# A change to a kernel

A Trainium2 kernel in raw Bass. Each change is traced through the code before it is run; then its result is given, and at the end why.

## The inputs

From the reference program:

~~~python
kernel_name = 'mk_conv_seq_d2_conv_nhwc384_r2_1a9451'
~~~

The reference program's inputs, by name, type and shape:

~~~text
x: float32 [8, 32, 32, 192]
L0_conv_w1: float32 [32, 17, 8, 24, 24, 2]
L0_conv_b1: float32 [32, 17, 8, 24, 2]
L0_conv_norm1_w: float32 [192]
L0_conv_norm1_b: float32 [192]
L0_conv_norm2_w: float32 [192]
L0_conv_norm2_b: float32 [192]
L0_conv_mlp_w1: float32 [192, 768]
L0_conv_mlp_b1: float32 [768]
L0_conv_mlp_w2: float32 [768, 192]
L0_conv_mlp_b2: float32 [192]
L1_conv_norm1_scale: float32 [192]
L1_conv_norm1_bias: float32 [192]
L1_conv_Wu: float32 [192, 192]
L1_conv_bu: float32 [192]
L1_conv_Wg: float32 [192, 192]
L1_conv_bg: float32 [192]
L1_conv_A: float32 [192, 192]
L1_conv_norm2_scale: float32 [192]
L1_conv_norm2_bias: float32 [192]
L1_conv_mlp_w1: float32 [192, 768]
L1_conv_mlp_b1: float32 [768]
L1_conv_mlp_w2: float32 [768, 192]
L1_conv_mlp_b2: float32 [192]
~~~

## The kernel

This version passes the check below. Parts that the changes do not touch are left out, as marked.

~~~python
import itertools
from contextlib import ExitStack
import numpy as np
import concourse.bass as bass
from concourse import mybir
F32 = mybir.dt.float32
F32R = mybir.dt.float32r
ALU = mybir.AluOpType
ACT = mybir.ActivationFunctionType
P = 128
B, H, W, C = 8, 32, 32, 192
WF = W // 2 + 1
NB, BS = 8, 24
HID = 4 * C
TOK = B * H * W
NT = TOK // P
TPB = NT // B
HH = P // W
HALF = C // 2
NH = NB // 2
NG = WF // 2
GT = 4
# ... lines 23 to 25 left out
MT = HID // P
C1 = C - P
STEPS = 8
RING = 4
EPS0, EPS1 = 1e-5, 1e-6
def dft_tables():
    h = np.arange(H)
    th = 2 * np.pi * np.outer(h, h) / H
    co, si = np.cos(th) / np.sqrt(H), np.sin(th) / np.sqrt(H)
    fw, iw = np.zeros((W, W)), np.zeros((W, W))
    for k in range(W // 2):
        fw[:, 2 * k] = co[:, k]
        iw[2 * k, :] = co[k] * (1 if k == 0 else 2)
        if k:
            fw[:, 2 * k + 1] = -si[:, k]
            iw[2 * k + 1, :] = -2 * si[k]
    fw[:, 1], iw[1, :] = co[:, W // 2], co[W // 2]
# ... lines 43 to 69 stand in the diff
        s[HALF + n, 1, n] = 1
    s = s.reshape(HALF + NH, -1)
    s[0:HALF, 0:NH] = np.kron(np.eye(NH), np.ones((BS, 1)))
    return s.astype(np.float32)
def passed(eng, sem, value):
    if not isinstance(value, int) or value > 0:
        eng.wait_ge(sem, value)
def words(tile_):
    return itertools.cycle([tile_[:, k:k + 1] for k in range(tile_.shape[1])])
def held(nc, dve, scratch, sem, value):
    passed(dve, sem, value)
# ... lines 81 to 88 left out
class Shared:
    def __init__(self, nc, ctx, t):
        sb = lambda name, shape, dt=F32: ctx.enter_context(nc.sbuf_tensor(name, shape, dt))
        self.nc, self.t = nc, t
        self.X = sb("X", [P, NT, C])
        self.mv = sb("mv", [P, NT, 2])
        self.ident = sb("ident", [P, P])
        self.inv_w = sb("inv_w", [P, P])
        self.tables = sb("tables", [P, 3])
        self.sem = lambda name: ctx.enter_context(nc.semaphore(name))
        self.columns = {}
# ... lines 100 to 115 left out
    def load_vectors(self, eng):
        t, n = self.t, 0
        loads = [(self.ident[:, :], t["ident"]), (self.inv_w[:, :], t["inv_w"])]
        for name, tile_ in self.columns.items():
            col = lambda a, b: t[name][a:b].rearrange("(c o) -> c o", o=1)
# ... lines 121 to 129 left out
        sb = lambda name, shape, dt=F32: ctx.enter_context(self.nc.sbuf_tensor(name, shape, dt))
# ... lines 131 to 147 left out
    def scan_loads(self):
# ... lines 149 to 152 left out
        loads += [(raw[:, A01_LOWER.start:A01_UPPER.stop], ws["A"][0:P, P:C])]
        for rows, order, diagonal in ((slice(0, C1), "UG", 0), (slice(C1, P), "GU", 1)):
            at = A11.start + C1 * diagonal
            loads += [(raw[rows, at:at + C1], ws["A"][P:C, P:C])]
            loads += [(raw[rows, UG11[diagonal].start + C1 * n:UG11[diagonal].start + C1 * (n + 1)], ws[k][P:C, P:C])
                      for n, k in enumerate(order)]
        loads += [(raw[:, UG01[0].start + C1 * n:UG01[0].start + C1 * (n + 1)], ws[k][0:P, P:C])
                  for n, k in enumerate("UGU")]
        return loads
    def scan_splits(self):
        cuts = [slice(0, SCAN_W // 2), slice(SCAN_W // 2, SCAN_W)]
        return [(self.raw[:, cut], self.wh[:, cut], self.wl[:, cut]) for cut in cuts]
W00, W10 = ({w: slice(2 * P * n + P * k, 2 * P * n + P * (k + 1)) for n, w in enumerate("UGA")} for k in range(2))
A01_UPPER, A01_LOWER = slice(6 * P, 7 * P), slice(6 * P + C1, 7 * P + C1)
A11 = slice(7 * P + C1, 8 * P + C1)
UG01 = [slice(8 * P + C1 * (k + 1), 9 * P + C1 * (k + 1)) for k in range(2)]
UG11 = [slice((9 + k) * P + 2 * C1, (10 + k) * P + 2 * C1) for k in range(2)]
SCAN_W = UG11[1].stop
def build(nc, t, out):
    with ExitStack() as ctx:
        sh = Shared(nc, ctx, t)
        F1 = nc.dram_tensor("rows_spectrum", [P, TPB, B * C], F32, kind="Internal").ap()
# ... lines 175 to 177 left out
        mlp(nc, t, sh, "L0_conv_", "norm2_w", "norm2_b", ACT.Gelu, EPS0, sh.XS, None)
        gated_scan(nc, t, sh)
        mlp(nc, t, sh, "L1_conv_", "norm2_scale", "norm2_bias", ACT.Gelu_apprx_tanh, EPS1, None, out)
def fourier(nc, t, sh, XS, F1):
    X = sh.X
    with ExitStack() as ctx:
        def sb(name, shape, dt=F32):
            return ctx.enter_context(nc.sbuf_tensor(name, shape, dt))
# ... lines 186 to 194 stand in the diff
        gm = sb("gm", [HALF, 2, NH])
        ngm = sb("ngm", [HALF, 2, NH])
        dc = sb("dc", [HALF, 2, NH])
        st = sb("st", [P, TPB, 6])
        mvb = [sb(f"mvb{s}", [P, TPB, 2]) for s in range(2)]
        scratch = words(sb("scratch", [P, 16]))
        sd, rs, shift = ([sb(f"{n}{s}", [P, TPB]) for s in range(2)] for n in ("sd", "rs", "shift"))
        XT = 3
        slab = [XS[:, B * k:B * (k + 1), :] for k in range(XT + 4)]
        xt, xn, d1 = slab[0:XT], slab[XT:XT + 2], slab[XT + 2:XT + 4]
        Wt = [X[0:HALF + NH, NT // RING * r:NT // RING * (r + 1), :].rearrange("p a c -> p (a c)").rearrange(
            "p (k h o r) -> p k h o r", k=2, h=H, o=BS) for r in range(RING)]
        spectrum = [sb("spectrum0", [P, 3 * NH * B * 2 * H]), sh.spectrum]
        S = [spectrum[k][0:HALF + NH, :].rearrange("p (a n b f) -> p a n b f", a=3, n=NH, b=B) for k in range(2)]
        d2 = [sb(f"d2{k}", [P, B, C]) for k in range(2)]
        Y = [sb(f"Y{k}", [P, NH * B, 2, H // 2]) for k in range(2)]
        Z = [sb(f"Z{k}", [P, B, 2, NH, H]) for k in range(2)]
        Zn = sb("Zn", [P, B, NH, H])
        d3 = [sb(f"d3{k}", [P, B * C]) for k in range(2)]
        ps = ctx.enter_context(nc.psum_tensor("psF", [P, 8, 512], F32))
# ... lines 215 to 221 left out
        w_in = [sem(f"w_in{r}") for r in range(RING)]
        hdft, spread_v, spread_a, shifted = sem("hdft"), sem("spread_v"), sem("spread_a"), sem("shifted")
        mixed, relu, turned, inv_done, d3_v, d3_a = (sem(n) for n in ("mixed", "relu", "turned", "inv_done", "d3_v", "d3_a"))
        x_v = t["x"].rearrange("b (t hh) w c -> t (hh w) b c", hh=HH)
        f1_r = F1.rearrange("(g j) t x -> g (j t) x", g=NG)
        w_v = t["L0_conv_w1"].rearrange("h k (s n) i o r -> s k (n i) h (o r)", s=2)
        b_v = t["L0_conv_b1"].rearrange("h k (s n) o r -> s k n h (o r)", s=2)
        units = [(0, 0), (0, 1), None] + [(g, s) for g in range(1, NG) for s in range(2)]
# ... lines 230 to 242 stand in the diff
            eng.dma_start(XS[g:P:NG, B * k:B * (k + 1), :].rearrange("p b c -> p (b c)"),
                          d3[g % 2][k:P:TPB, :]).then_inc(sh.last_in[k] if g == NG - 1 else sh.rows_in[g % 2], 16)
        block = ctx.enter_context(nc.Block())
        @block.sync
        def _(sp):
            sp.dma_start(fwd_w[:, :], t["fwd_w"]).then_inc(row_table, 16)
            with nc.allow_non_contiguous_dma(reason="vectors as columns"):
                for s in range(2):
                    for dst, name in ((gamma, "L0_conv_norm1_w"), (beta, "L0_conv_norm1_b")):
                        sp.dma_start(dst[:, s:s + 1], t[name].rearrange("(s c o) -> s c o", s=2, o=1)[s]).then_inc(columns_in, 16)
                sp.dma_start(mask[:, :], t["block_ones"][0:HALF, 0:NH]).then_inc(columns_in, 16)
            for k in range(2):
                sp.dma_start(spectrum[k][HALF:HALF + NH, :], t["block_ones"][HALF:HALF + NH, :]).then_inc(ones_in, 16)
            def load_piece(u, i):
                r, k, rows = u % RING, i % 2, slice(H // 4 * (i // 2), H // 4 * (i // 2 + 1))
                s, at = (k, WF - 1) if units[u] is None else (units[u][1], 2 * units[u][0] + k)
                into = Wt[r][:, k].rearrange("p h o r -> p h (o r)")
                sp.dma_start(into[0:HALF, rows], w_v[s, at][:, rows]).then_inc(w_in[r], 16)
                if i < 2:
                    sp.dma_start(into[HALF:HALF + NH], b_v[s, at]).then_inc(w_in[r], 16)
            for i in range(STEP):
                sp.wait_ge(d1_done, 2 * TPB + 2 * i)
                load_piece(0, i)
            sp.wait_ge(d2_in[1], 16)
            for i in range(STEP):
                load_piece(1, i)
            for u in range(2, UNITS):
                for i in range(STEP):
                    sp.wait_ge(mixed, STEP * (u - 2) + i + 1)
                    load_piece(u, i)
            def again(u, half):
                r = u % RING
                sp.dma_start(X[:, B * (2 * r + half):B * (2 * r + half + 1), :], x_v[2 * r + half]).then_inc(sh.x_back[r], 16)
            for n, (u, half) in enumerate(itertools.product((UNITS - 4, UNITS - 3), range(2))):
                sp.wait_ge(mixed, STEP * (UNITS - 2) + 2 * n + 1)
                again(u, half)
# ... lines 279 to 286 stand in the diff
        def _(pool):
            def load(k):
                if k >= XT:
                    pool.wait_ge(normed, TPB // 2 * (k - XT + 1))
                    pool.wait_ge(normed_a, TPB // 2 * (k - XT + 1))
                pool.dma_start(xt[k % XT], x_v[k]).then_inc(x_in[k % XT], 16)
            for k in range(XT):
                load(k)
            for k in range(TPB):
                if k + XT < TPB:
                    load(k + XT)
                pool.wait_ge(d1_done, 4 * (k + 1))
# ... lines 299 to 306 stand in the diff
        @block.scalar
        def _(act):
            act.dma_start(fwd_h[:, :], t["fwd_h"]).then_inc(consts, 16)
            act.dma_start(fwd_h0[:, :], t["fwd_h0"]).then_inc(consts, 16)
            act.dma_start(inv_h[:, :], t["inv_h"]).then_inc(consts, 16)
            def root(k):
                act.wait_ge(eps_in, k + 1)
                nc.scalar.activation(sd[k % 2][:, :], mvb[k % 2][:, :, 1], ACT.Sqrt).then_inc(rooted, 1)
            def normalise(k):
                s = k % 2
                act.wait_ge(recip, 2 * k + 2)
                passed(act, rows_done, 4 * (k - 1))
                for b in range(B // 2, B):
                    nc.scalar.activation(xn[s][:, b, :], xt[k % XT][:, b, :], ACT.Identity, bias=shift[s][:, b:b + 1],
                                         scale=rs[s][:, b:b + 1]).then_inc(normed_a, 1)
            def rows_out(k):
                s = k % 2
                for q in range(4):
                    act.wait_ge(rows_done, 4 * k + q + 1)
                    if q == 0:
                        passed(act, f1_out[s], 16 * (k // 2))
                    nc.scalar.activation(d1[s][:, 2 * q:2 * q + 2, :],
                                         ps[:, 4 * s + q, 0:2 * C].rearrange("p (t c) -> p t c", t=2),
                                         ACT.Copy).then_inc(d1_done, 1)
# ... lines 331 to 334 left out
                    root(k + 1)
                rows_out(k)
            def spectrum_rows(g):
                act.dma_start(d2[g % 2][:, :, :].rearrange("p b c -> p (b c)"), f1_r[g]).then_inc(d2_in[g % 2], 16)
            for s in range(2):
                act.wait_ge(f1_out[s], 16 * TPB // 2)
            for g in range(2):
# ... lines 342 to 356 stand in the diff
                for q in range(2):
                    act.wait_ge(mixed, STEP * u + STEP // 2 * (q + 1))
                    nc.scalar.activation(
# ... lines 360 to 370 stand in the diff
                rectify(u)
                if u + 2 < UNITS:
                    spread(u + 2)
                    for g in range(NG - 2):
                        if u + 2 == last_of[g]:
                            spectrum_rows(g + 2)
                for g in range(NG):
                    if u == last_of[g] + 1:
                        inverse_out(g, 0)
                    elif u == last_of[g] + 2:
# ... lines 381 to 388 stand in the diff
        def _(dve):
            nc.vector.memset(ps[:, 0:4, :].rearrange("p q x -> p (q x)"), 0.0).then_inc(cleared, 1)
            def measure(k):
                s = k % 2
                dve.wait_ge(x_in[k % XT], 16 * (k // XT + 1))
                held(nc, dve, scratch, aggr, TPB * k)
                for b in range(B):
                    nc.vector.bn_stats(st[:, b, :], xt[k % XT][:, b, :]).then_inc(stats, 1)
                passed(dve, normed, TPB // 2 * (k - 1))
                held(nc, dve, scratch, normed_a, TPB // 2 * (k - 1))
                held(nc, dve, scratch, stats, TPB * (k + 1))
                for b in range(B):
# ... lines 401 to 403 left out
            def scales(k):
# ... lines 405 to 408 left out
                nc.vector.scalar_tensor_tensor(shift[s][:, :], mvb[s][:, :, 0], -1.0, rs[s][:, :], ALU.mult,
                                               ALU.mult).then_inc(recip, 1)
            def normalise(k):
                s = k % 2
                passed(dve, rows_done, 4 * (k - 1))
                for b in range(B // 2):
                    nc.vector.tensor_scalar(xn[s][:, b, :], xt[k % XT][:, b, :], mvb[s][:, b, 0:1], rs[s][:, b:b + 1],
                                            ALU.subtract, ALU.mult).then_inc(normed, 1)
# ... lines 417 to 421 left out
                normalise(k)
            dve.wait_ge(columns_in, 16 * 5)
            for s in range(2):
                nc.vector.tensor_scalar(gm[:, s, :], mask[:, :], gamma[:, s:s + 1], None, ALU.mult).then_inc(masked, 1)
                nc.vector.tensor_scalar(dc[:, s, :], mask[:, :], beta[:, s:s + 1], float(np.sqrt(H * W)), ALU.mult,
                                        ALU.mult).then_inc(masked, 1)
            dve.wait_ge(masked, 4)
# ... lines 429 to 446 stand in the diff
            def turn(u):
                dve.wait_ge(relu, 2 * (u + 1))
                if units[u] is None:
# ... lines 450 to 465 stand in the diff
                turn(u)
                if u + 2 < UNITS:
                    spread(u + 2)
                for g in range(NG):
                    if u == last_of[g] + 1:
                        inverse_out(g, 0)
                    elif u == last_of[g] + 2:
                        inverse_out(g, 1)
            for half in range(2):
                inverse_out(NG - 1, half)
        @block.tensor
        def _(pe):
            pe.wait_ge(row_table, 16)
            pe.wait_ge(cleared, 1)
            for k in range(TPB):
                s = k % 2
                for q in range(4):
                    pe.wait_ge(normed if q < 2 else normed_a, TPB // 2 * k + 2 * (q % 2) + 2)
                    if q == 0:
                        passed(pe, d1_done, 4 * (k - 1))
                    pe.matmul(ps[:, 4 * s + q, 0:2 * C], fwd_w[:, :],
                              xn[s][:, 2 * q:2 * q + 2, :].rearrange("p t c -> p (t c)"),
                              start=True, stop=True).then_inc(rows_done, 1)
            def spread_done(u):
                pe.wait_ge(spread_v, spread_by["v"][u])
                pe.wait_ge(spread_a, spread_by["a"][u])
            def columns(u):
                g = 0 if units[u] is None else units[u][0]
# ... lines 494 to 511 stand in the diff
                spread_done(u)
                if u == 0:
                    pe.wait_ge(ones_in, 32)
                for hl in range(H // 2):
                    q, col = hl // 8, 2 * NH * B * (hl % 8)
                    if hl % 8 == 0 and u >= 2:
                        pe.wait_ge(relu, 2 * (u - 2) + q + 1)
                    for part in range(2):
                        for j in range(4):
                            k, h = j // 2, H // 2 * (j % 2) + hl
                            mm = pe.matmul(ps[H * j:H * j + BS, 2 * (u % 2) + q, col:col + 2 * NH * B],
                                           Wt[r][:, k, h, :, part],
                                           S[u % 2][:, 1 - part:3 - part, :, :, k * H + h].rearrange("p a n b -> p (a n b)"),
                                           start=(part == 0), stop=(part == 1), skip_group_check=True)
                    if hl % 2 == 1:
                        mm.then_inc(mixed, 1)
            def inverse(g, half):
# ... lines 529 to 547 stand in the diff
            columns(1)
            for u in range(UNITS):
                products(u)
                if u + 2 < UNITS:
                    columns(u + 2)
                for g in range(NG):
                    if u == last_of[g] + 1:
                        inverse(g, 0)
                    elif u == last_of[g] + 2:
                        inverse(g, 1)
            for half in range(2):
                inverse(NG - 1, half)
def inverse_rows(nc, t, sh, XS):
    mv = sh.mv
    with ExitStack() as ctx:
        def sb(name, shape, dt=F32):
            return ctx.enter_context(nc.sbuf_tensor(name, shape, dt))
        def sem(name):
            return ctx.enter_context(nc.semaphore(name))
        inv_w = sh.inv_w
# ... lines 568 to 571 left out
        ps = ctx.enter_context(nc.psum_tensor("psI", [P, 8, 512], F32))
# ... lines 573 to 575 left out
        x_v = t["x"].rearrange("b (t hh) w c -> t (hh w) b c", hh=HH)
        block = ctx.enter_context(nc.Block())
        @block.sync
        def _(sp):
            for k in range(TPB):
                sp.wait_ge(sh.last_in[k], 16)
            for r in (0, RING - 1):
                for k in (2 * r, 2 * r + 1):
                    sp.dma_start(sh.X[:, B * k:B * (k + 1), :], x_v[k]).then_inc(sh.x_back[r], 16)
        @block.tensor
        def _(pe):
            for s in range(2):
                pe.wait_ge(sh.rows_in[s], 16 * TPB * (NG // 2 - s))
            for k in range(TPB):
                pe.wait_ge(sh.last_in[k], 16)
                passed(pe, xs_done, 4 * (k - 1))
                for q in range(4):
                    at = B * k + 2 * q
# ... lines 594 to 597 left out
        def _(act):
            def slab(k):
                for q in range(4):
                    at = B * k + 2 * q
                    act.wait_ge(rows_done, 4 * k + q + 1)
                    nc.scalar.activation(XS[:, at:at + 2, :],
                                         ps[:, 4 * (k % 2) + q, 0:2 * C].rearrange("p (t c) -> p t c", t=2),
                                         ACT.Copy).then_inc(xs_done, 1)
# ... lines 606 to 612 left out
        def _(dve):
            def image(b):
# ... lines 615 to 624 left out
                nc.vector.tensor_scalar(mv[:, bass.ds(b * TPB, TPB), :], mvb[:, :, :], 1.0, None,
                                        ALU.mult).then_inc(filed, 1)
# ... lines 627 to 632 left out
def high_parts(scalar, act, splits, loaded, count, done):
    act.wait_ge(loaded, count)
    for raw, hi, lo in splits:
        scalar.activation(hi, raw, ACT.Copy).then_inc(done, 1)
# ... lines 637 to 640 left out
def mlp(nc, t, sh, pre, wname, bname, gelu, eps, XS, out):
# ... lines 642 to 646 left out
    with ExitStack() as ctx:
        def sb(name, shape, dt=F32):
            return ctx.enter_context(nc.sbuf_tensor(pre + name, shape, dt))
        def sem(name):
            return ctx.enter_context(nc.semaphore(pre + name))
# ... lines 652 to 658 left out
        part = sb("part", [P, 2, C])
# ... lines 660 to 662 left out
        LT = GT
# ... lines 664 to 669 left out
        ps = ctx.enter_context(nc.psum_tensor(pre + "ps", [P, 8, 512], F32))
        TB, RB, AB = 0, 2, 4
# ... lines 672 to 679 left out
        block = ctx.enter_context(nc.Block())
        @block.sync
        def _(sp):
            if loads:
                sp.wait_ge(zeroed, 2)
                for dst, src in loads:
                    sp.dma_start(dst, src).then_inc(loaded, 16)
            if out is not None:
                o_v = out.rearrange("b (t hh) w c -> t (hh w) b c", hh=HH)
                def store(n, tiles):
                    sp.wait_ge(x_done, n + tiles)
                    sp.dma_start(o_v[n // B][:, n % B:n % B + tiles, :], X[:, n:n + tiles, :]).then_inc(stored, 16)
# ... lines 692 to 695 left out
                sp.wait_ge(stored, 16 * (N - 1 + GT))
        @block.gpsimd
        def _(pool):
# ... lines 699 to 701 left out
            def group(i):
                if XS is None:
                    pool.wait_ge(normed, GT * (i + 1))
                for k in range(GT):
                    nc.gpsimd.tensor_tensor(X[:, GT * i + k, :], X[:, GT * i + k, :], b2[:, :],
                                            ALU.add).then_inc(biased if XS is None else based, 1)
# ... lines 708 to 719 left out
        def _(act):
# ... lines 721 to 725 left out
            def channels(i):
                for k in range(2):
                    act.wait_ge(tposed, 2 * i + k + 1)
                    passed(act, t_lo, 2 * (i - 1) + k + 1)
                    nc.scalar.activation(y[:, k, :], ps[:, TB + k, :], ACT.Identity, bias=bet[:, k:k + 1],
                                         scale=gam[:, k:k + 1]).then_inc(y_done, 1)
                for k, dst in enumerate((thi, tst)):
                    act.wait_ge(y_done, 2 * i + k + 1)
                    passed(act, fc1, MT * i)
                    nc.scalar.activation(dst[:, :], y[:, k, :], ACT.Copy).then_inc(t_hi, 1)
# ... lines 736 to 741 left out
            def high(i, m):
# ... lines 743 to 746 left out
                nc.scalar.activation(hhi[:, m, :], hf[:, m % 3, :], ACT.Copy).then_inc(h_hi, 1)
# ... lines 748 to 762 left out
        def _(dve):
# ... lines 764 to 771 left out
            def measure_source(n):
                at = late + LT * n
                for k in range(LT):
                    if k == 0:
                        held(nc, dve, scratch, aggr_x, LT * n)
                    nc.vector.bn_stats(st_x[:, k, :], SRC[:, at + k, :]).then_inc(stats_x, 1)
# ... lines 778 to 782 left out
                nc.vector.tensor_scalar(mv[:, bass.ds(at, LT), :], mv_x[:, :, :], 1.0, None, ALU.mult).then_inc(filed_x, 1)
# ... lines 784 to 802 left out
            def output(i, k):
# ... lines 804 to 807 left out
                nc.vector.tensor_tensor(part[:, k % 2, :], ps[:, AB + k, 0:C], X[:, n, :], ALU.add).then_inc(parted, 1)
# ... lines 809 to 818 left out
            def collect(i):
                if out is None:
# ... lines 821 to 825 left out
                    nc.vector.tensor_scalar(mv[:, bass.ds(GT * i, GT), :], mvb[:, :, :], 1.0, None,
                                            ALU.mult).then_inc(filed, 1)
# ... lines 828 to 859 left out
        def _(pe):
            def turn(i):
                for k in range(2):
                    passed(pe, y_done, 2 * (i - 1) + k + 1)
                    for j in range(GT):
# ... lines 865 to 869 left out
                        mm = pe.transpose(ps[:, TB + k, P * j:P * j + P], src, ident[:, :])
                    mm.then_inc(tposed, 1)
            def first(i):
                for m in range(MT):
                    n = MT * i + m
                    cut = slice(P * m, P * m + P)
# ... lines 876 to 880 left out
                    for q, (w, x) in enumerate(terms):
                        if m == 0 and q == 2:
                            pe.wait_ge(t_lo, 2 * i + 2)
                        mm = pe.matmul(ps[:, RB + m % 2, :], w, x[:, :], start=(q == 0), stop=(q == 4))
                    mm.then_inc(fc1, 1)
            def second(i, by_tile=False):
                passed(pe, x_done, GT * i)
                order = [(m, k) for m in range(MT) for k in range(GT)]
# ... lines 889 to 891 left out
                for m, k in order:
                    if k == 0:
                        pe.wait_ge(h_lo, MT * i + m + 1)
                    cut = slice(P * k, P * k + P)
                    full = (hhi[:, m, cut], w2hl[:, m].rearrange("p a c -> p (a c)"), ps[:, AB + k, 0:2 * C])
                    low = (hlo[:, m, cut], w2hl[:, m, 0, :], ps[:, AB + k, C:2 * C])
                    for n, (x, w, o) in enumerate((full, low) if m == 0 else (low, full)):
                        mm = pe.matmul(o, x, w, start=(m == 0 and n == 0), stop=(m == MT - 1 and n == 1),
                                       skip_group_check=True)
                    if m == MT - 1:
                        mm.then_inc(fc2, 1)
# ... lines 903 to 910 left out
def gated_scan(nc, t, sh):
# ... lines 912 to 914 left out
    with ExitStack() as ctx:
        def sb(name, shape, dt=F32):
            return ctx.enter_context(nc.sbuf_tensor("sc_" + name, shape, dt))
        def sem(name):
            return ctx.enter_context(nc.semaphore("sc_" + name))
        NP = NT // (4 * GT)
# ... lines 921 to 932 left out
        ps = ctx.enter_context(nc.psum_tensor("sc_ps", [P, 8, 512], F32))
# ... lines 934 to 942 left out
        ROUNDS = [("back", 0, 0), ("back", 0, 1), ("back", 0, 2), ("turn", 1, 0), ("turn", 1, 1), ("back", 0, 3),
# ... lines 944 to 949 left out
        TILES = (2, 0, 1)
# ... lines 951 to 960 left out
        block = ctx.enter_context(nc.Block())
        @block.sync
        def _(sp):
            for dst, src in loads:
                sp.dma_start(dst, src).then_inc(loaded, 16)
# ... lines 966 to 968 left out
        def _(pool):
# ... lines 970 to 974 left out
            def low(i, c, s):
                q = Q[c]
                for j in (2, 1):
                    pool.wait_ge(q["h_hi"], HL * i + 3 * s + place[j])
                    pool.wait_ge(q["mm"], MM * i + 3 * (s + 2))
# ... lines 980 to 992 left out
        def _(act):
# ... lines 994 to 1006 left out
            def channels(m, c, tiles=range(3)):
                for j in tiles:
                    act.wait_ge(tposed, 3 * m + j + 1)
                    passed(act, y_lo, 3 * m + j - 1)
                    nc.scalar.activation(y[:, (3 * c + j) % 2, :], ps[:, bank_of["turn", c, j], :], ACT.Identity,
                                         bias=bet[:, column(j)], scale=gam[:, column(j)]).then_inc(y_done, 1)
                    act.wait_ge(y_done, 3 * m + j + 1)
                    nc.scalar.activation(ych[c][:, j, :], y[:, (3 * c + j) % 2, :], ACT.Copy).then_inc(y_hi, 1)
            def branch(i, c, w):
                q = Q[c]
                lower, upper = slice(0, C1), slice(C1, P)
                u, g = (prod[c], bu, ACT.Identity), (gate[c], bg, ACT.Sigmoid)
                dst, bias, func = u if w == "U" else g
                base, done = (0, "u_out") if w == "U" else (3, "g_out")
                act.wait_ge(q["mm"], MM * i + base + place[2])
                to = lower if w == "U" else upper
                for (third, by, fn), fr in ((u, to), (g, upper if w == "U" else lower)):
                    ins = nc.scalar.activation(third[to, 2, :], ps[fr, 3 * c + 2, :], fn, bias=by[fr, column(2)])
                ins.then_inc(q[done], 1)
                for j in range(2):
                    act.wait_ge(q["mm"], MM * i + base + place[j])
                    nc.scalar.activation(dst[:, j, :], ps[:, 3 * c + j, :], func,
                                         bias=bias[:, column(j)]).then_inc(q[done], 1)
            def high(i, c, s):
                q = Q[c]
                for j in TILES:
                    if s == 0:
                        act.wait_ge(q["fixed"], 3 * i + place[j])
                        nc.scalar.activation(hi[c][:, j, :], nfix[c][:, j, :], ACT.Copy,
                                             scale=-1.0).then_inc(q["h_hi"], 1)
                    else:
                        act.wait_ge(q["h_done"], HL * i + 3 * (s - 1) + place[j])
                        if j == 2:
                            act.wait_ge(q["mm"], MM * i + 3 * (s + 2))
                        nc.scalar.activation(hi[c][:, j, :], value(c, s)[:, j, :], ACT.Copy).then_inc(q["h_hi"], 1)
# ... lines 1042 to 1066 left out
        def _(dve):
# ... lines 1068 to 1071 left out
            nc.vector.scalar_tensor_tensor(shift[:, :], mv[:, :, 0], -1.0, rs[:, :], ALU.mult,
                                           ALU.mult).then_inc(recip, 1)
            def fix(i, c):
                q = Q[c]
                for j in TILES:
                    dve.wait_ge(q["u_out"], 3 * i + place[j])
                    dve.wait_ge(q["g_out"], 3 * i + place[j])
                    nc.vector.scalar_tensor_tensor(nfix[c][:, j, :], gate[c][:, j, :], 1.0, prod[c][:, j, :],
                                                   ALU.subtract, ALU.mult).then_inc(q["fixed"], 1)
                for j in TILES:
                    dve.wait_ge(q["h_hi"], HL * i + place[j])
                    nc.vector.scalar_tensor_tensor(lo[c][:, j, :], nfix[c][:, j, :], -1.0, hi[c][:, j, :].bitcast(F32),
                                                   ALU.mult, ALU.subtract).then_inc(q["h_lo"], 1)
            def step(i, c, s):
                q = Q[c]
                for j in TILES:
                    dve.wait_ge(q["mm"], MM * i + 3 * (s + 1) + place[j])
# ... lines 1089 to 1095 left out
                    step_product.then_inc(q["mult"], 1)
                    dve.wait_ge(q["mult"], 9 * i + 3 * SUMMED.index(s) + place[j])
# ... lines 1098 to 1107 left out
            def add_back(i, c, k, bank):
# ... lines 1109 to 1111 left out
                for a, b, part in ((0, P, v[:, 0:2 * P]), (P, C, v[:, 2 * P:])):
                    dst = X[:, bass.ds(m * ST, ST), a:b].rearrange("p (h j) c -> p h j c", h=2)[:, :, k]
                    nc.vector.tensor_tensor(dst, dst, part.rearrange("p (h c) -> p h c", h=2), ALU.add).then_inc(x_done, 1)
# ... lines 1115 to 1119 left out
            def collect(i):
# ... lines 1121 to 1125 left out
                nc.vector.tensor_scalar(mv[:, bass.ds(i * 2 * ST, 2 * ST), :], mvb[:, :, :], 1.0, None,
                                        ALU.mult).then_inc(filed, 1)
            def pair(i):
                back = not (isinstance(i, int) and i == 0)
                last = isinstance(i, int) and i == NP - 1
# ... lines 1131 to 1167 left out
        def _(pe):
            def turn(m, c, j):
                for k in range(GT):
# ... lines 1171 to 1178 left out
                    mm = pe.transpose(ps[:, bank_of["turn", c, j], P * k:P * k + P], xn[:, k, P * j:P * j + P], ident[:, :])
                mm.then_inc(tposed, 1)
            def turn_back(i, c, k, bank):
                q = Q[c]
                for j in TILES:
                    if k == 0:
                        pe.wait_ge(q["h_done"], HL * i + 3 * (STEPS - 2) + place[j])
                    mm = pe.transpose(ps[:, bank, P * j:P * j + P], hid[c][:, j, P * k:P * k + P], ident[:, :])
                mm.then_inc(turned_back, 1)
            def bank_free(i, kind, c, j):
                n = ROUNDS.index((kind, c, j)) - 2
                at = i
                if n < 0:
                    n, at = n + len(ROUNDS), i - 1
# ... lines 1193 to 1204 left out
            def product(c, w, h, l, high_in, low_in, midway=None, third_free=None):
                def bank(b):
                    return ps[:, 3 * c + b, :]
                def term(out, ww, rows, cols, x, j, first=False, last=False):
                    return pe.matmul(out, ww[rows, cols], x[rows, j, :], start=first, stop=last, skip_group_check=True)
                every, lower, upper = slice(0, P), slice(0, C1), slice(C1, P)
                if w == "A":
                    from_last, from_first = (every, A11), {0: [A01_LOWER], 1: [A01_UPPER]}
                else:
                    half = 0 if w == "U" else 1
                    from_last = (every, UG11[half])
                    from_first = {half: [UG01[half]], 1 - half: []}
                order = TILES if w == "A" else (0, 1, 2)
                third = False
                for j in order:
                    high_in(j)
                    for ww in (wh, wl):
                        if j < 2:
                            term(bank(j), ww, every, W00[w], h, j, first=(ww is wh))
                    if third_free and (j == 2 or from_first[j]) and not third:
                        third_free()
                    for ww in (wh, wl):
                        if j == 2:
                            term(bank(2), ww, *from_last, h, 2, first=not third)
                            third = True
                        else:
                            for cols in from_first[j]:
                                term(bank(2), ww, every, cols, h, j, first=not third)
                                third = True
                if midway:
                    midway()
                for j in TILES:
                    low_in(j)
                    if j == 2:
                        term(bank(2), wh, *from_last, l, 2)
                        continue
                    term(bank(j), wh, every, W00[w], l, j)
                    for cols in from_first[j]:
                        mm = term(bank(2), wh, every, cols, l, j, last=(j == 1 or not from_first[1]))
                mm.then_inc(Q[c]["mm"], 1)
                for ww, x in ((wh, h), (wl, h), (wh, l)):
                    for j, rows in enumerate((lower, upper)):
                        mm = term(bank(j), ww, rows, W10[w], x, 2, last=(x is l))
                        if x is l:
                            mm.then_inc(Q[c]["mm"], 1)
# ... lines 1250 to 1264 left out
            def advance(i, c, s):
                q = Q[c]
                last = isinstance(i, int) and (i, c, s) == (NP - 1, 1, STEPS - 1)
# ... lines 1268 to 1318 left out
~~~

## The check

Each version is built for the chip and then run in the instruction-level simulator with its race detector on. The run must end, and the outputs must be finite and agree with the reference within bounds. A version can fail by a data race, a semaphore race, a deadlock, NaN or inf, wrong values, a read of memory that it has not written, or a refusal by the build. The simulator fills memory that was never written with NaN and refuses most reads of bytes that still belong to an earlier tile.

## Change 1, to the kernel above

~~~diff
--- before.py
+++ after.py
@@ -43,27 +43,27 @@
     eye = np.eye(HH)
     def order(shape, axes):
         return np.arange(P).reshape(shape).transpose(axes).reshape(-1)
-    fwd_w = np.kron(eye, fw)[:, order((HH, NG, 4), (1, 0, 2))]
-    inv_w = np.kron(eye, iw)[order((HH, NG, 4), (0, 2, 1))]
-    spread = order((4, TPB, HH), (2, 0, 1))
-    parts = order((2, 2, H), (1, 0, 2))
-    halves = order((2, 2, 2, H // 2), (0, 2, 1, 3))
+    fwd_w = np.kron(eye, fw)[:, order((HH, NG, 2, 2), (1, 2, 0, 3))]
+    inv_w = np.kron(eye, iw)[order((HH, NG, 2, 2), (2, 0, 3, 1))]
+    spread = np.arange(2 * H).reshape(2, TPB, HH).transpose(2, 0, 1).reshape(-1)
+    halves = np.arange(2 * H).reshape(2, 2, H // 2).transpose(1, 0, 2).reshape(-1)
     fc = np.block([[co, -si], [si, co]])
     ic = np.block([[co, si], [-si, co]])
     z = np.zeros((2 * H, 2 * H))
-    fwd_h = np.block([[fc, z], [z, fc]])
-    inv_h = np.block([[ic, z], [z, ic]])
-    first, nyquist = np.zeros((P, P)), np.zeros((P, 2 * H))
-    first[0:H, 0:2 * H] = fc[0:H]
-    first[2 * H:, 2 * H:] = fc
-    nyquist[H:2 * H] = fc[0:H]
-    fwd_h0 = np.concatenate([first[:, parts], nyquist], 1)[spread]
-    inv_0, inv_n = inv_h.copy(), np.zeros((2, P, P))
-    inv_0[:, H:2 * H] = 0
-    for s in range(2):
-        inv_n[s, 2 * H * s:2 * H * (s + 1), H:2 * H] = ic[:, 0:H]
-    inv_h = np.concatenate([m[halves][:, spread] for m in (inv_h, inv_0, inv_n[0], inv_n[1])], 1)
-    return [np.ascontiguousarray(a.astype(np.float32)) for a in (fwd_w, inv_w, fwd_h[spread][:, parts], fwd_h0, inv_h)]
+    real = fc.copy()
+    real[H:] = 0
+    nyquist = np.zeros((2 * H, 2 * H))
+    nyquist[H:] = fc[0:H]
+    fwd_h = np.concatenate([fc[spread], fc[spread]])
+    fwd_h0 = np.concatenate([np.concatenate([real[spread], fc[spread]]), np.concatenate([nyquist[spread], z])], 1)
+    ib = ic[halves][:, spread]
+    real, last = ic.copy(), np.zeros((2 * H, 2 * H))
+    real[:, H:] = 0
+    last[:, H:] = ic[:, 0:H]
+    real, last = real[halves][:, spread], last[halves][:, spread]
+    first = np.block([[real, z], [z, ib]])
+    inv_h = np.concatenate([np.concatenate([ib, ib]), first, np.block([[last, z], [z, z]]), np.block([[z, z], [last, z]])], 1)
+    return [np.ascontiguousarray(a.astype(np.float32)) for a in (fwd_w, inv_w, fwd_h, fwd_h0, inv_h)]
 def block_ones():
     s = np.zeros((HALF + NH, 3, NH, B, 2 * H))
     for n in range(NH):
@@ -186,9 +186,9 @@
         def sem(name):
             return ctx.enter_context(nc.semaphore(name))
         fwd_w = sb("fwd_w", [P, P])
-        fwd_h = sb("fwd_h", [P, P])
-        fwd_h0 = sb("fwd_h0", [P, P + 2 * H])
-        inv_h = sb("inv_h", [P, 4 * P])
+        fwd_h = sb("fwd_h", [P, 2 * H])
+        fwd_h0 = sb("fwd_h0", [P, 4 * H])
+        inv_h = sb("inv_h", [P, 2 * H + 3 * P])
         gamma = sb("gamma", [HALF, 2])
         beta = sb("beta", [HALF, 2])
         mask = sb("mask", [HALF, NH])
@@ -230,13 +230,14 @@
         UNITS, STEP = len(units), 8
         last_of = [2] + [2 * g + 2 for g in range(1, NG)]
         def operations(u, engine):
-            halves = 2 if units[u] is None else 1
-            return 3 * NH * halves + (NH if u < 2 and engine == "v" else 0)
+            return 3 * NH + (NH if u < 2 and engine == "v" else 0)
         spread_by = {e: list(itertools.accumulate(operations(u, e) for u in range(UNITS))) for e in "va"}
-        def slots(u):
-            if units[u] is None:
-                return [(slice(H * s, H * (s + 1)), s) for s in range(2)]
-            return [(slice(0, 2 * H), units[u][1])]
+        lower, upper = slice(0, 2 * H), slice(2 * H, P)
+        def half_of(u, k):
+            return k if units[u] is None else units[u][1]
+        def copies(g, half):
+            n = 2 * g + half + 1
+            return n if g == 0 else 2 * n - 2
         def col_bank(u):
             return 6 if u == 1 else 4
         def scatter(eng, g, k):
@@ -279,8 +280,8 @@
             for n, (dst, src) in enumerate(sh.mlp_loads("L0_conv_")):
                 sp.wait_ge(mixed, STEP * (UNITS - 1) + n + 1)
                 sp.dma_start(dst, src).then_inc(sh.raw_in, 16)
-            sp.wait_ge(d3_v, 2 * NG)
-            sp.wait_ge(d3_a, 2 * NG)
+            sp.wait_ge(d3_v, copies(NG - 1, 1))
+            sp.wait_ge(d3_a, copies(NG - 1, 1))
             for k in (0, 3, 6):
                 scatter(sp, NG - 1, k)
         @block.gpsimd
@@ -299,8 +300,8 @@
                 pool.dma_start(F1[:, k, :], d1[k % 2].rearrange("p b c -> p (b c)")).then_inc(f1_out[k % 2], 16)
             n_vectors = sh.load_vectors(pool)
             for g in range(NG):
-                pool.wait_ge(d3_v, 2 * (g + 1))
-                pool.wait_ge(d3_a, 2 * (g + 1))
+                pool.wait_ge(d3_v, copies(g, 1))
+                pool.wait_ge(d3_a, copies(g, 1))
                 for k in range(TPB) if g < NG - 1 else (1, 4, 7):
                     scatter(pool, g, k)
             pool.wait_ge(sh.vectors_in, 16 * n_vectors)
@@ -342,15 +343,14 @@
                 spectrum_rows(g)
             act.wait_ge(masked, 5)
             def spread(u):
-                act.wait_ge(hdft, u + 1)
+                act.wait_ge(hdft, 2 * (u + 1))
                 if u >= 2:
                     act.wait_ge(mixed, STEP * (u - 1))
-                v = ps[0:HALF, col_bank(u) + 1, :].rearrange("p (b r f) -> p r b f", b=B // 2, r=2)
-                for cut, of in slots(u):
-                    for part, n in itertools.product(range(3), range(NH)):
-                        scale = (ngm if part == 0 else gm)[:, of, n:n + 1]
-                        nc.scalar.activation(S[u % 2][0:HALF, part, n, B // 2:, cut], v[:, int(part != 1), :, cut], ACT.Copy,
-                                             scale=scale).then_inc(spread_a, 1)
+                v = ps[0:HALF, col_bank(u) + 1, :].rearrange("p (b r h) -> p r b h", b=B, r=2)
+                for part, n in itertools.product(range(3), range(NH)):
+                    scale = (ngm if part == 0 else gm)[:, half_of(u, 1), n:n + 1]
+                    nc.scalar.activation(S[u % 2][0:HALF, part, n, :, H:], v[:, int(part != 1)], ACT.Copy,
+                                         scale=scale).then_inc(spread_a, 1)
             def rectify(u):
                 if u >= 2:
                     act.wait_ge(turned, u - 1)
@@ -360,11 +360,13 @@
                         Y[u % 2][:, :, :, 8 * q:8 * q + 8].rearrange("p m r h -> p h r m"),
                         ps[:, 2 * (u % 2) + q, :].rearrange("p (h r m) -> p h r m", h=8, r=2), ACT.Relu).then_inc(relu, 1)
             def inverse_out(g, half):
-                j = 2 * half + 1
-                act.wait_ge(inv_done, 4 * g + j + 1)
+                act.wait_ge(inv_done, 8 * g + 4 * (half + 1))
                 if g >= 2 and half == 0:
                     act.wait_ge(sh.rows_in[g % 2], 16 * TPB * (g // 2))
-                nc.scalar.activation(d3[g % 2][:, 384 * j:384 * j + 384], ps[:, 7, 0:384], ACT.Copy).then_inc(d3_a, 1)
+                for to, fr, j in [(slice(0, P), slice(0, P), 1)] if g == 0 else [(upper, lower, 0), (upper, upper, 1)]:
+                    at = NH * HALF * (2 * half + j)
+                    nc.scalar.activation(d3[g % 2][to, at:at + NH * HALF], ps[fr, 7, 0:NH * HALF],
+                                         ACT.Copy).then_inc(d3_a, 1)
             spread(0)
             spread(1)
             for u in range(UNITS):
@@ -381,8 +383,8 @@
                         inverse_out(g, 1)
             for half in range(2):
                 inverse_out(NG - 1, half)
-            act.wait_ge(d3_v, 2 * NG)
-            act.wait_ge(d3_a, 2 * NG)
+            act.wait_ge(d3_v, copies(NG - 1, 1))
+            act.wait_ge(d3_a, copies(NG - 1, 1))
             for k in (2, 5):
                 scatter(act, NG - 1, k)
         @block.vector
@@ -429,18 +431,16 @@
             nc.vector.tensor_scalar(ngm[:, :, :], gm[:, :, :], -1.0, None, ALU.mult).then_inc(masked, 1)
             dve.wait_ge(masked, 5)
             def spread(u):
-                dve.wait_ge(hdft, u + 1)
+                dve.wait_ge(hdft, 2 * (u + 1))
                 if u >= 2:
                     dve.wait_ge(mixed, STEP * (u - 1))
-                v = ps[0:HALF, col_bank(u), :].rearrange("p (b r f) -> p r b f", b=B // 2, r=2)
-                for cut, of in slots(u):
-                    for part, n in itertools.product(range(3), range(NH)):
-                        scale = (ngm if part == 0 else gm)[:, of, n:n + 1]
-                        nc.vector.tensor_scalar(S[u % 2][0:HALF, part, n, 0:B // 2, cut], v[:, int(part != 1), :, cut], scale,
-                                                None, ALU.mult).then_inc(spread_v, 1)
+                v = ps[0:HALF, col_bank(u), :].rearrange("p (b r h) -> p r b h", b=B, r=2)
+                for part, n in itertools.product(range(3), range(NH)):
+                    scale = (ngm if part == 0 else gm)[:, half_of(u, 0), n:n + 1]
+                    nc.vector.tensor_scalar(S[u % 2][0:HALF, part, n, :, 0:H], v[:, int(part != 1)], scale,
+                                            None, ALU.mult).then_inc(spread_v, 1)
                 if u < 2:
                     dve.wait_ge(spread_v, spread_by["v"][u] - NH)
-                    dve.wait_ge(spread_a, spread_by["a"][u])
                     for n in range(NH):
                         nc.vector.tensor_scalar(S[u][0:HALF, 1, n, :, 0], S[u][0:HALF, 1, n, :, 0], dc[:, u, n:n + 1],
                                                 None, ALU.add).then_inc(spread_v, 1)
@@ -450,16 +450,17 @@
                     into = Zn[:, :, :, :]
                 else:
                     g, s = units[u]
-                    passed(dve, inv_done, 4 * (g - 1))
+                    passed(dve, inv_done, 8 * (g - 1))
                     into = Z[g % 2][:, :, s, :, :]
                 nc.vector.transpose(into.rearrange("p b n o -> p n b o"),
                                     Y[u % 2][:, :, :, :].rearrange("p m r h -> p m (r h)")).then_inc(turned, 1)
             def inverse_out(g, half):
-                j = 2 * half
-                dve.wait_ge(inv_done, 4 * g + j + 1)
+                dve.wait_ge(inv_done, 8 * g + 4 * (half + 1))
                 if g >= 2 and half == 0:
                     dve.wait_ge(sh.rows_in[g % 2], 16 * TPB * (g // 2))
-                nc.vector.tensor_copy(d3[g % 2][:, 384 * j:384 * j + 384], ps[:, 6, 0:384]).then_inc(d3_v, 1)
+                for to, fr, j in [(slice(0, P), slice(0, P), 0)] if g == 0 else [(lower, lower, 0), (lower, upper, 1)]:
+                    at = NH * HALF * (2 * half + j)
+                    nc.vector.tensor_copy(d3[g % 2][to, at:at + NH * HALF], ps[fr, 6, 0:NH * HALF]).then_inc(d3_v, 1)
             spread(0)
             spread(1)
             for u in range(UNITS):
@@ -494,18 +495,16 @@
                 pe.wait_ge(d2_in[g % 2], 16 * (g // 2 + 1))
                 if u >= 2:
                     spread_done(0 if u == 2 else u - 1)
-                at = col_bank(u)
-                for b in range(B):
-                    bank, col = at + b // 4, P * (b % 4)
+                for b, k in itertools.product(range(B), range(2)):
+                    out = ps[0:HALF, col_bank(u) + k, 2 * H * b:2 * H * (b + 1)]
                     if units[u] is None:
-                        for s in range(2):
-                            out = ps[0:HALF, bank, col:col + P].rearrange("p (r f) -> p r f", r=2)[:, :, H * s:H * (s + 1)]
-                            mm = pe.matmul(out, d2[0][:, b, HALF * s:HALF * (s + 1)], fwd_h0[:, P:], start=True, stop=True)
+                        mm = pe.matmul(out, d2[0][:, b, HALF * k:HALF * (k + 1)], fwd_h0[:, 2 * H:], start=True, stop=True)
                     else:
-                        s = units[u][1]
-                        mm = pe.matmul(ps[0:HALF, bank, col:col + P], d2[g % 2][:, b, HALF * s:HALF * (s + 1)],
-                                       fwd_h0[:, 0:P] if g == 0 else fwd_h[:, :], start=True, stop=True)
-                mm.then_inc(hdft, 1)
+                        table, s, rows = fwd_h0 if g == 0 else fwd_h, units[u][1], (lower, upper)[k]
+                        mm = pe.matmul(out, d2[g % 2][rows, b, HALF * s:HALF * (s + 1)], table[rows, 0:2 * H],
+                                       start=True, stop=True)
+                    if b == B - 1:
+                        mm.then_inc(hdft, 1)
             def products(u):
                 r = u % RING
                 pe.wait_ge(w_in[r], 16 * (STEP + 2) * (u // RING + 1))
@@ -529,19 +528,26 @@
                 if half == 0:
                     pe.wait_ge(turned, last_of[g] + 1)
                 z = Z[g % 2][:, :, :, :, 0:BS].rearrange("p b s n o -> p (b s n) o")
+                if g or half:
+                    before = copies(g, half - 1) if half else copies(g - 1, 1)
+                    pe.wait_ge(d3_v, before)
+                    pe.wait_ge(d3_a, before)
+                if g:
+                    for j, k in itertools.product(range(2), range(2)):
+                        rows, cols = (lower, upper)[k], (lower, upper)[j]
+                        at = 4 * NH * (2 * half + j)
+                        pe.matmul(ps[cols, 6 + k, 0:NH * HALF], inv_h[rows, 0:2 * H], z[rows, at:at + 4 * NH],
+                                  start=True, stop=True, skip_group_check=True).then_inc(inv_done, 1)
+                    return
                 for j in (2 * half, 2 * half + 1):
-                    if g or j >= 2:
-                        done = 4 * g + j - 2
-                        pe.wait_ge(d3_v if j % 2 == 0 else d3_a, done // 2 + 1)
-                    out = ps[:, 6 + j % 2, 0:2 * C]
-                    mm = pe.matmul(out, inv_h[:, P if g == 0 else 0:2 * P if g == 0 else P], z[:, 4 * NH * j:4 * NH * (j + 1)],
-                                   start=True, stop=(g > 0), skip_group_check=True)
-                    if g == 0:
-                        for s in range(2):
-                            mm = pe.matmul(out.rearrange("p (b s c) -> p b s c", b=2, s=2)[:, :, s],
-                                           inv_h[:, (2 + s) * P:(3 + s) * P], Zn[:, 2 * j:2 * j + 2, :, 0:BS],
-                                           start=False, stop=True, skip_group_check=True)
-                    mm.then_inc(inv_done, 1)
+                    out = ps[:, 6 + j % 2, 0:NH * HALF]
+                    pe.matmul(out, inv_h[:, 2 * H:2 * H + P], z[:, 4 * NH * j:4 * NH * (j + 1)], start=True, stop=False,
+                              skip_group_check=True)
+                    for s in range(2):
+                        at = 2 * H + P * (s + 1)
+                        mm = pe.matmul(out.rearrange("p (b s c) -> p b s c", b=2, s=2)[:, :, s], inv_h[:, at:at + P],
+                                       Zn[:, 2 * j:2 * j + 2, :, 0:BS], start=False, stop=True, skip_group_check=True)
+                    mm.then_inc(inv_done, 2)
             pe.wait_ge(d1_done, 4 * TPB)
             pe.wait_ge(consts, 16 * 3)
             columns(0)
~~~

### Trace

1. Hunks in order.
   - `dft_tables`: new row and column orders; `fwd_h` becomes 64 wide, `fwd_h0` 128, `inv_h` 448.
   - Tiles `fwd_h`, `fwd_h0`, `inv_h` shrink to match.
   - `operations`, `half_of`, `copies`, `lower`/`upper` replace `slots`.
   - sync, gpsimd and scalar scatter waits on `d3_v`/`d3_a` use `copies`.
   - ACT and DVE `spread`: `hdft` doubled, split by frequency `k` rather than by batch; DVE drops a `spread_a` wait.
   - ACT and DVE `inverse_out`: banks 7 and 6, copies that move between 64-partition halves.
   - `turn`: `inv_done` at 8 per group.
   - PE `columns`: K=64 matmuls into bank `col_bank(u) + k`.
   - PE `inverse`: four 64x64 matmuls per half for g > 0, counts of 2 for g = 0.

2. Forward layout. Row DFT columns are now ordered (g, k, hh, ri), so with `"(g j) t x -> g (j t) x"` a partition of `d2` is 64k + 16hh + 8ri + t. `spread` lists (hh, r, t) with value 32r + 4t + hh, the same order. Rows 0:64 hold k=0 and rows 64:128 hold k=1, so `d2[g % 2][rows, ...]` with `table[rows, 0:2 * H]` pairs matching rows. For g=0, `real[H:] = 0` discards the ri=1 slot, which carries Nyquist, and `nyquist[H:] = fc[0:H]` picks it up in columns 64:128 with zeros below. Layout agrees.

3. Column output. `out = ps[0:HALF, col_bank(u) + k, 64b:64b+64]`: b=7 ends at 512, exactly one bank. The view `(b r h)` is 8·2·32 = 512. Destination `S[..., n, :, 0:H]` and source `v[:, r]` are both [96, 8, 32]. For the Nyquist unit, bank k holds channel half k, and `half_of(u, k)` returns k; otherwise it returns s. Products read `k * H + h`, so the slot meaning is retained.

4. Do two row tiles collide in a PSUM bank? The Trainium skill's PSUM page forbids different row tiles in one bank at once. In `columns` k=0 always goes to bank 4 (or 6) and k=1 to bank 5 (or 7). In `inverse`, `ps[cols, 6 + k]` with `rows = (lower, upper)[k]` fixes bank 6 to lower rows and bank 7 to upper rows. Reuse with full-height rows comes only after `spread_done` or the `copies` waits. No collision.

5. `hdft`. Increments occur at b=7 for k=0 and k=1, so unit u ends at 2(u+1): u=0 gives 2, u=8 gives 18, u=16 gives 34. Both spreads wait `2 * (u + 1)`. Each reads one bank of its own, DVE the even one and ACT the odd. `columns(u)` waits `spread_done(u - 1)` (or 0 for u=2) on both engines before rewriting. Counts: v is 16 for u < 2 and 12 after, a is 12; the loops issue 3·4 plus 4 adds. Equal.

6. Is the dropped `spread_a` wait needed? The DC add touches `S[u][0:HALF, 1, n, :, 0]`, column 0 for all eight b. DVE now writes 0:32 for all b and ACT writes 32:64. The add's operand is DVE's own, covered by `spread_v >= spread_by - NH`. The writes interleave at 32-element runs but share no byte. PE's `spread_done` still waits for both engines. The removed wait guards nothing now.

7. Inverse layout. After 32x32 block transposes, a `Z` partition is 64k + 32·hhalf + 16r + hl. `halves` lists (hhalf, r, hl) with value 32r + 16hhalf + hl, which matches. For g > 0, row half k against column half j takes z columns 16(2·half+j) onward, 16·24 = 384 wide, into `ps[cols_j, 6+k]`. DVE takes bank 6 (k=0): (lower from lower, j=0), (lower from upper, j=1). ACT takes bank 7 (k=1) into upper. `d3` gets frequency k on rows 64k and batch block j at 384(2·half+j), four blocks filling 1536. `scatter` sends (k, hh, ri) at stride 8 plus g, and `inv_w` rows are ordered (k, hh, ri, g). Consistent.

8. g=0. `inv_h` columns: 0:64 `ib`, 64:192 `first`, 192:320 and 320:448 Nyquist. `at = 64 + 128(s+1)` gives 192 and 320. `Zn` rows 0:64 hold s=0, rows 64:128 s=1, and both `last` blocks map to lower columns, the slot ri=1 that `real[:, H:] = 0` left empty. Accumulation opens with `start=True` on all 384 columns; the later matmuls add into written bits.

9. Counts. `copies`: g=0 gives 1, 2; g=1 gives 4, 6; g=7 gives 28, 30. Real increments are 1 per half for g=0 and 2 after: 2 + 7·4 = 30. `inv_done` is 2+2 per half at g=0 and 4 afterwards, 8 per group; waits are `8 * g + 4 * (half + 1)`. `turn` waits 8(g−1): g=2 needs 8, meaning group 0's reads of `Z[0]` are done. Exact.

10. Does the increment of 2 on a matmul matter? The Trainium skill's overview says compute semaphores go by 1. The printed lines show no other compute increment above 1, and no line shows the builder refusing it; each wait falls on a multiple of 4, so the arithmetic holds. This remains a small residual risk.

11. Deadlock? PE `inverse(g, 0)` runs at u = 2g+3 and waits `copies(g-1, 1)`, which DVE and ACT reach in iteration u−1 after `spread(u+1)`; that needs `columns(u+1)`, issued by PE in iteration u−1. `inverse(g, 1)` waits for copies issued in iteration u−1 likewise. At the end, `inverse(7, 0)` needs 26, filed in iteration 16 after `products(16)`; `inverse(7, 1)` needs 28, which follows `inverse(7, 0)`. First use, g=0 half 0, has no wait, yet banks 6 and 7 were drained because `products(1)` ran `spread_done(1)`. No cycle.

12. Bank sharing and reuse. For g > 0 PE waits both `d3_v` and `d3_a` before touching banks 6 and 7 in `inverse`, and each reader waits for all four matmuls. `d3` rewriting keeps the `rows_in` wait on each engine. `d2` reload follows ACT's `spread(last_of[g])`, which now needs both final column matmuls. Closed.

13. Operand legality. Matmul operands share starts 0 or 64, and outputs start at 0 or 64. Copies from partitions 64:128 to 0:64 have one input, as ACT already does in `branch`, and DVE's single PSUM input is allowed. Space only shrinks.

14. Forecast. No layout mismatch or missing order appears. The riskiest access is the half-crossing copy out of banks 6 and 7 against the next inverse matmuls, closed by `pe.wait_ge(d3_v, before)` and `pe.wait_ge(d3_a, before)`. A pass is expected, with the increment of 2 as the main doubt.

Verdict before the run: it passes the check (chance of passing: 87 in 100).

### Result

The version passed the check. It also gave the right result on a Trainium2 chip.

## Why change 1 passed

A near version failed with a data race:

~~~text
PsumBankConflict: PSUM bank conflict (core 0): PE WRITE(psF) and the earlier PE WRITE(psF) both use PSUM bank 4, partitions 0-31, and nothing orders them: the earlier instruction is PE instruction #39 and engine PE is only synchronized with PE instructions through #32. PSUM collision: two Tensor Engine matmuls from different row tiles (stationary operands at SBUF partitions 0 and 64, tiling mode 64x128) write the same PSUM bank quadrant (partitions 0-95 and 0-95) without ordering. The PE array runs different row tiles of one tiling mode concurrently; on trn2 this is NRT error 1004 (PSUM_COLLISION) at 4 or more fp32 columns per matmul and silently wrong sums at 1-2 columns.
[cut]
~~~

From that version to this one (the hunks that bear on the fault; 3 others are left out):

~~~diff
--- before.py
+++ after.py
@@ -502,22 +496,14 @@
                 if u >= 2:
                     spread_done(0 if u == 2 else u - 1)
-                at = col_bank(u)
-                if units[u] is None:
-                    for b, s in itertools.product(range(B), range(2)):
-                        out = ps[0:HALF, at + b // 4, P * (b % 4):P * (b % 4 + 1)].rearrange("p (r f) -> p r f", r=2)
-                        mm = pe.matmul(out[:, :, H * s:H * (s + 1)], d2[0][:, b, HALF * s:HALF * (s + 1)],
-                                       fwd_h0[:, 2 * H:], start=True, stop=True)
-                    mm.then_inc(hdft, 2)
-                    return
-                table, s = fwd_h0 if g == 0 else fwd_h, units[u][1]
-                for turn in range(2):
-                    for b in range(B // 2):
-                        for k in (0, 1) if turn == 0 else (1, 0):
-                            n, rows = (k + turn) % 2, (lower, upper)[k]
-                            out = ps[0:HALF, at + n, P * b:P * (b + 1)].rearrange("p (r k h) -> p k r h", r=2, k=2)[:, k]
-                            mm = pe.matmul(out, d2[g % 2][rows, B // 2 * n + b, HALF * s:HALF * (s + 1)],
-                                           table[rows, 0:2 * H], start=True, stop=True)
-                            if turn and b == B // 2 - 1:
-                                mm.then_inc(hdft, 1)
+                for b, k in itertools.product(range(B), range(2)):
+                    out = ps[0:HALF, col_bank(u) + k, 2 * H * b:2 * H * (b + 1)]
+                    if units[u] is None:
+                        mm = pe.matmul(out, d2[0][:, b, HALF * k:HALF * (k + 1)], fwd_h0[:, 2 * H:], start=True, stop=True)
+                    else:
+                        table, s, rows = fwd_h0 if g == 0 else fwd_h, units[u][1], (lower, upper)[k]
+                        mm = pe.matmul(out, d2[g % 2][rows, b, HALF * s:HALF * (s + 1)], table[rows, 0:2 * H],
+                                       start=True, stop=True)
+                    if b == B - 1:
+                        mm.then_inc(hdft, 1)
             def products(u):
                 r = u % RING
~~~

The change splits each forward column matmul, outside the Nyquist unit, from 128 rows into two 64-row matmuls, so `d2[g % 2][rows, b, ...]` starts at partition 0 or 64. These are two row tiles of the PE array. The deciding rule is in the Trainium skill's PSUM page and is repeated by the message: different row tiles may not write the same PSUM bank and quadrant at the same time, and software must keep them apart. TensorE queue order does not do so.

The line that keeps this right is `out = ps[0:HALF, col_bank(u) + k, 2 * H * b:2 * H * (b + 1)]`. Row half k always writes its own bank: for unit 0, bank 4 from rows 0:64 and bank 5 from rows 64:128.

The near version instead chose `n, rows = (k + turn) % 2, (lower, upper)[k]` and wrote bank `at + n`. In turn 0 bank 4 took lower rows; in turn 1 it took upper rows, with no wait on the first turn's matmuls. The message names exactly this: bank 4, stationary operands at partitions 0 and 64, partitions 0-95. The two turns are the pair: among the printed lines, nothing else writes bank 4 of `psF` from operands at partitions 0 and 64 without a wait between the writes.

The kernel before the change used full-height operands in `columns`, hence one row tile. In `inverse`, `ps[cols, 6 + k, ...]` keeps the same split.

The trace in hindsight. The forecast was right. Step 4 decided it: it named the row-tile rule and closed it with one bank per row half in both `columns` and `inverse`, the point on which the near version failed.

Step 11 holds: "banks 6 and 7 were drained because `products(1)` ran `spread_done(1)`" is sound, and "`inverse(g, 0)` runs at u = 2g+3" holds for g = 0 too. `last_of[0]` is 2, so g = 0 gives 3, and g = 1 gives 5; the formula stands for every g below 7, while `inverse(7, 0)` runs after the loop, as the step goes on to say.

The pass settles step 10's doubt: the build accepted `mm.then_inc(inv_done, 2)`, and the chip result was right.

To carry over. When a matmul is split along its contraction rows into operands of one tiling mode starting at different partitions, check that each row tile keeps its own PSUM bank, or that a wait or an explicit drain separates the two tiles' writes to a shared bank and quadrant.
